# A change to a kernel

A Trainium2 kernel in raw Bass. Each change is traced through the code before it is run; then its result is given, and at the end why.

## The inputs

From the reference program:

~~~python
kernel_name = 'mk_flamingo_gated_d1_seqx_r4_ab7b42'
~~~

The reference program's inputs, by name, type and shape:

~~~text
x: float32 [4, 512, 1024]
ctx_4096: float32 [4, 64, 1024]
mask_BxSxS2_ff0: float32 [4, 512, 64]
g_xattn: float32 [1]
g_ffn: float32 [1]
L0_xattn_wq: float32 [1024, 4096]
L0_xattn_wk: float32 [1024, 1024]
L0_xattn_wv: float32 [1024, 1024]
L0_xattn_wo: float32 [4096, 1024]
L0_ffn_weight: float32 [1024, 1024]
L0_ffn_bias: float32 [1024]
L0_ffn_gate_w: float32 [8, 1024]
L0_ffn_in_channel_scale: float32 [8, 1024]
L0_ffn_out_channel_scale: float32 [8, 1024]
~~~

## The kernel

This version passes the check below. Parts that the changes do not touch are left out, as marked.

~~~python
from contextlib import ExitStack
import concourse.bass as bass
import numpy as np
from concourse import mybir
ALU = mybir.AluOpType
ACT = mybir.ActivationFunctionType
AX = mybir.AxisListType
F32 = mybir.dt.float32
F32R = mybir.dt.float32r
P = 128
B, S, D = 4, 512, 1024
SK = 64
HQ, HKV, DK = 32, 8, 128
E = 8
EPS = 1e-5
T = B * S
KT = D // P
HP = HQ // 2
HALF = DK // 2
TT = S // P
CTX = B * SK
GP = HKV // 2
NLN = T // P
PB = 2
NQ = 4
QW = D // NQ
# ... lines 27 to 32 stand in the diff
        return
    eng.wait_ge(semaphore, count)
def three(pe, out, hi, lo, rhs_hi, rhs_lo, first, last, **kw):
    pe.matmul(out, hi, rhs_hi, start=first, stop=False, **kw)
    pe.matmul(out, hi, rhs_lo, start=False, stop=False, **kw)
    return pe.matmul(out, lo, rhs_hi, start=False, stop=last, **kw)
def prepare(nc, a, scratch, x_hi, x_lo, w_raw, w_hi, w_lo, ident):
    NU = 2 * HKV
    UNITS = NU + 2
    KH = KT // 2
    XB = 3
    with ExitStack() as ctx:
        def sb(name, shape, dt=F32):
            return ctx.enter_context(nc.sbuf_tensor(name, shape, dt))
        def sem(name):
            return ctx.enter_context(nc.semaphore(name))
# ... lines 49 to 52 left out
        x_in = sb("x_in", [P, XB, D])
# ... lines 54 to 76 left out
        w_lo_ready = sem("kw_lo_ready")
# ... lines 78 to 102 left out
        def _(sp):
            def load_unit(n):
                if n >= 4:
                    sp.wait_ge(w_lo_ready, 2 * (n - 3))
# ... lines 107 to 109 left out
            def load_x(i):
                wait(sp, xn_ready, i - XB + 1)
                sp.dma_start(x_in[:, i % XB], a["x"][i * P:(i + 1) * P, :]).then_inc(x_in_sem[i % XB], 16)
            for h in range(2):
                src = a["ctx_t"].rearrange("(k p) t -> p k t", p=P)[:, half(h)]
                sp.dma_start(ctx_raw[:, half(h)], src).then_inc(ctx_in[h], 16)
# ... lines 116 to 154 left out
        def _(act):
# ... lines 156 to 182 left out
            act.dma_start(ident[:], a["ident"]).then_inc(ident_in, 16)
# ... lines 184 to 201 left out
            for i in range(2):
                act.wait_ge(v_stored[i], 32 * HKV // 2)
        @block.gpsimd
        def _(pool):
            def reciprocal_deviation(i):
# ... lines 207 to 211 left out
                nc.gpsimd.tensor_tensor(mean_rstd[at], mean_var[:, i % 2, 0:1], rstd[at], ALU.mult).then_inc(mean_rstd_ready, 1)
                pool.wait_ge(mean_rstd_ready, i + 1)
                nc.gpsimd.tensor_tensor(shift[at], mean_rstd[at], minus_one[:], ALU.mult).then_inc(shift_ready, 1)
# ... lines 215 to 218 left out
            for n in range(UNITS):
                for h in range(2):
                    pool.wait_ge(w_hi_ready, 2 * n + h + 1)
                    nc.gpsimd.tensor_tensor(w_lo[:, n % 2, half(h)], raw(n)[:, half(h)], w_hi[:, n % 2, half(h)].bitcast(F32),
                                            ALU.subtract).then_inc(w_lo_ready, 1)
# ... lines 224 to 226 left out
        def _(dve):
# ... lines 228 to 238 left out
            def rotate(gp):
# ... lines 240 to 245 left out
                nc.vector.tensor_tensor(k_rot[:, 3], k1, sin_k[:], ALU.mult).then_inc(k_read, 1)
# ... lines 247 to 249 left out
            def value_low(g):
                dve.wait_ge(v_hi_ready, g + 1)
                wait(dve, v_stored[g % 2], 32 * (g // 2))
                nc.vector.tensor_tensor(v_lo[:, g % 2], kv_ps[g % 4][:, 0:CTX], v_hi[:, g % 2].bitcast(F32),
                                        ALU.subtract).then_inc(v_lo_ready, 1)
# ... lines 255 to 261 left out
            for h in range(2):
                dve.wait_ge(ctx_hi_ready, h + 1)
                nc.vector.tensor_tensor(ctx_lo[:, half(h)], ctx_raw[:, half(h)], ctx_hi[:, half(h)].bitcast(F32),
                                        ALU.subtract).then_inc(ctx_lo_ready, 1)
            dve.wait_ge(tables_in, 32)
            for n in range(NU + 2):
                if n + 1 < NLN:
                    statistics(n + 1)
                if 0 <= n - 1 < HKV and (n - 1) % 2 == 1:
                    rotate((n - 1) // 2)
                if HKV <= n - 1 < NU:
# ... lines 273 to 279 stand in the diff
        def sb(name, shape, dt=F32):
            return ctx.enter_context(nc.sbuf_tensor(name, shape, dt))
        def ps(name, shape):
            return ctx.enter_context(nc.psum_tensor(name, shape, F32))
        def sem(name):
            return ctx.enter_context(nc.semaphore(name))
        key_raw = sb("key_raw", [P, 2, B, P])
        key_hi = sb("key_hi", [P, 2, B, P], F32R)
        key_lo = sb("key_lo", [P, 2, B, P], F32R)
        cos_q = sb("cos_q", [P, S])
        sin_q = sb("sin_q", [P, S])
# ... lines 291 to 297 left out
        probs = sb("probs", [P, TT, 2, SK])
# ... lines 299 to 310 left out
        w_lo_ready = sem("w_lo_ready")
# ... lines 312 to 315 left out
        q_done = sem("q_done")
# ... lines 317 to 325 left out
        shifted_ready = sem("shifted_ready")
        exps_ready = sem("exps_ready")
        sum_ready = sem("sum_ready")
        inv_ready = sem("inv_ready")
        probs_ready = sem("probs_ready")
# ... lines 331 to 337 stand in the diff
                slot(0, j, False)
            end = HKV - 1 if peel_last else HKV
            with eng.Fori(1, end) as g:
                for j in range(STEPS_G):
                    slot(g, j, False)
            if peel_last:
                for j in range(STEPS_G):
                    slot(HKV - 1, j, True)
            for j in range(STEPS_G, STEPS_G + 3):
                slot(HKV - 1, j, True)
# ... lines 348 to 352 left out
        def _(sp):
            def load_w(hp, c):
                wait(sp, w_lo_ready, 2 * (hp - 2) + c + 1)
                sp.dma_start(w_raw[:, c], a["wq"][bass.ds(hp, 1), c].rearrange("o p k n -> p (o k) n")).then_inc(w_in[c], 16)
            def load_keys(g):
                wait(sp, key_lo_ready, g)
                for c in range(2):
                    for h in range(2):
                        src = scratch["keys"][c].rearrange("(g f) t -> g f t", f=HALF)[bass.ds(g, 1)]
                        sp.dma_start(key_raw[h * HALF:(h + 1) * HALF, c, :, h * SK:(h + 1) * SK],
                                     src.rearrange("o f (b s) -> (o f) b s", b=B)).then_inc(key_in, 16)
# ... lines 364 to 369 stand in the diff
                    load_w(hp, 1)
                if has(g, j, 3):
                    i = (j - 3) % 2
# ... lines 373 to 378 stand in the diff
            sp.dma_start(cos_q[:], a["cos_q"]).then_inc(consts_in, 16)
            sp.dma_start(sin_q[:], a["sin_q"]).then_inc(consts_in, 16)
            sp.dma_start(mask[:], a["mask"]).then_inc(consts_in, 16)
# ... lines 382 to 389 stand in the diff
                b = j % B
                u = STEPS_G * g + j
                hp = 2 * g + j // B
                if b == 0 and ks[0] == 0:
                    wait(pe, w_hi_ready, 2 * (hp - 1) + c + 1)
                    wait(pe, w_lo_ready, 2 * (hp - 1) + c + 1)
                if c == 0 and ks[0] == 0:
                    wait(pe, prod_ready, 2 * u - 2)
                for k in ks:
                    at = (slice(None), k, slice(b * S, (b + 1) * S))
                    last = three(pe, q_ps[2 * (j % 2) + c][:], w_hi[:, c, k, :], w_lo[:, c, k, :], x_hi[at], x_lo[at],
                                 k == 0, k == KT - 1)
                if ks[-1] == KT - 1:
                    last.then_inc(q_done, 1)
# ... lines 404 to 437 left out
        def _(act):
            def split_w(hp, c):
                act.wait_ge(w_in[c], 16 * hp)
                wait(act, q_done, 2 * B * hp - 1 + c)
                nc.scalar.copy(w_hi[:, c], w_raw[:, c]).then_inc(w_hi_ready, 1)
            def slot(g, j, last):
                u = STEPS_G * g + j
                hp = 2 * g + j // B
                if has(g, j, 3):
                    i = (j - 3) % 2
                    act.wait_ge(pt_done, u - 2)
                    wait(act, pt_stored[i], 32 * (4 * g + (j - 3) // 2))
# ... lines 450 to 473 left out
        def _(pool):
            def split_w(hp, c):
                pool.wait_ge(w_hi_ready, 2 * (hp - 1) + c + 1)
                nc.gpsimd.tensor_tensor(w_lo[:, c], w_raw[:, c], w_hi[:, c].bitcast(F32), ALU.subtract).then_inc(w_lo_ready, 1)
            def slot(g, j, last):
# ... lines 479 to 482 left out
                if j == 1:
                    pool.wait_ge(key_hi_ready, g + 1)
                    nc.gpsimd.tensor_tensor(key_lo[:], key_raw[:], key_hi[:].bitcast(F32), ALU.subtract).then_inc(key_lo_ready, 1)
                if has(g, j, 1):
                    for c in range(2):
                        pool.wait_ge(q_hi_ready, 2 * u - 1 + c)
                        nc.gpsimd.tensor_tensor(q_lo[:, c], rot[:, 2 * c], q_hi[:, c].bitcast(F32),
                                                ALU.subtract).then_inc(q_lo_ready, 1)
                if has(g, j, 2):
                    pool.wait_ge(inv_ready, u - 1)
                    wait(pool, pt_done, u - 2)
                    nc.gpsimd.tensor_tensor(probs[:], exps[:], row_inv[:].unsqueeze(3).to_broadcast([P, TT, 2, SK]),
                                            ALU.mult).then_inc(probs_ready, 1)
# ... lines 496 to 499 left out
        def _(dve):
            def slot(g, j, last):
                u = STEPS_G * g + j
                if has(g, j, 1):
                    q1, q2 = q_ps[2 * ((j - 1) % 2)][:], q_ps[2 * ((j - 1) % 2) + 1][:]
                    dve.wait_ge(q_done, 2 * u)
                    wait(dve, q_lo_ready, 2 * u - 2)
                    nc.vector.tensor_tensor(rot[:, 0], q1, cos_q[:], ALU.mult)
                    nc.vector.tensor_tensor(rot[:, 1], q2, sin_q[:], ALU.mult).then_inc(prod_ready, 1)
                    nc.vector.tensor_tensor(rot[:, 2], q2, cos_q[:], ALU.mult)
                    dve.wait_ge(prod_ready, 2 * u - 1)
                    nc.vector.tensor_tensor(rot[:, 0], rot[:, 0], rot[:, 1], ALU.subtract).then_inc(rot_ready, 1)
                    nc.vector.tensor_tensor(rot[:, 3], q1, sin_q[:], ALU.mult).then_inc(prod_ready, 1)
                    dve.wait_ge(prod_ready, 2 * u)
                    nc.vector.tensor_tensor(rot[:, 2], rot[:, 2], rot[:, 3], ALU.add).then_inc(rot_ready, 1)
                if has(g, j, 2):
# ... lines 516 to 523 left out
                    nc.vector.tensor_tensor(shifted[:], shifted[:], row_max[:].unsqueeze(3).to_broadcast([P, TT, 2, SK]),
                                            ALU.subtract).then_inc(shifted_ready, 1)
                if has(g, j, 3):
                    i = (j - 3) % 2
                    dve.wait_ge(pt_hi_ready, u - 2)
                    nc.vector.tensor_tensor(pt_lo[:, i], pt_ps[:], pt_hi[:, i].bitcast(F32), ALU.subtract).then_inc(pt_lo_ready, 1)
                if has(g, j, 2):
                    dve.wait_ge(exps_ready, u - 1)
                    wait(dve, probs_ready, u - 2)
                    nc.vector.tensor_reduce(row_sum[:], exps[:], AX.X, ALU.add).then_inc(sum_ready, 1)
                    dve.wait_ge(sum_ready, u - 1)
                    nc.vector.reciprocal(row_inv[:], row_sum[:]).then_inc(inv_ready, 1)
# ... lines 536 to 542 stand in the diff
        def ps(name, shape):
            return ctx.enter_context(nc.psum_tensor(name, shape, F32))
        def sem(name):
            return ctx.enter_context(nc.semaphore(name))
        NBUF = WO_BUFS
# ... lines 548 to 571 stand in the diff
        vw_hi_ready = sem("vw_hi_ready")
        vw_lo_ready = sem("vw_lo_ready")
        av_done = sem("av_done")
        acc_done = sem("acc_done")
        acc_read = sem("acc_read")
        block = ctx.enter_context(nc.Block())
        def over_quarters(eng, quarter):
            quarter(0, 0, (0, 1))
            with eng.Fori(1, NQ - 1) as q:
                quarter(0, q, (0, q + 1))
            quarter(0, NQ - 1, (1, 0))
            with eng.Fori(0, NQ - 1) as q:
                quarter(1, q, (1, q + 1))
            quarter(1, NQ - 1, None)
        def place(pair, q, hp):
# ... lines 587 to 616 stand in the diff
            sp.dma_start(ahead["attn"][:], attn_block(scratch, 0)).then_inc(ahead["attn_in"], 16)
            for name in ("g_ffn", "row_is_hi", "gate_t"):
                sp.dma_start(ahead[name][:], a[name]).then_inc(ahead["small_in"], 16)
            sp.wait_ge(wo_lo_ready, PAIRS * NQ * HP)
            sp.dma_start(ahead["x"], x_block(a, 0)).then_inc(ahead["x_in"], 16)
        @block.tensor
# ... lines 623 to 628 stand in the diff
                cols = slice(pair * PB * SK, (pair + 1) * PB * SK)
                for h in range(2):
                    last = three(pe, vw_ps[i][:, h, :], vt_hi[:, g, cols], vt_lo[:, g, cols],
                                 wo_hi[:, i, h, :], wo_lo[:, i, h, :], True, True)
                last.then_inc(vw_done, 1)
            def probs_times(pair, q, hp):
                n, i = place(pair, q, hp), hp % NBUF
                pe.wait_ge(vw_hi_ready, n + 1)
                pe.wait_ge(vw_lo_ready, n + 1)
                pe.wait_ge(p_in[hp], 32 * (pair + 1))
                for bank in range(NACC):
                    d, b = bank // PB, bank % PB
                    if hp == 0:
                        wait(pe, acc_read, NACC * (pair * NQ + q - 1) + bank + 1)
                    last = three(pe, acc_ps[bank][:], vw_hi[:, i, b, d * P:(d + 1) * P], vw_lo[:, i, b, d * P:(d + 1) * P],
                                 p_hi[:, hp, b * S:(b + 1) * S], p_lo[:, hp, b * S:(b + 1) * S], hp == 0, hp == HP - 1)
                    if hp == HP - 1 and bank < NACC - 1:
                        last.then_inc(acc_done, 1)
                last.then_inc(av_done, 1)
            def quarter(pair, q, following):
                for hp in range(HP):
                    if hp + VW_AHEAD < HP:
                        values_wo(pair, q, hp + VW_AHEAD)
# ... lines 652 to 658 stand in the diff
        @block.scalar
        def _(act):
            def split_wo(pair, q, hp):
                n, i = place(pair, q, hp), hp % NBUF
                act.wait_ge(wo_in[i], 16 * ((pair * NQ + q) * (HP // NBUF) + hp // NBUF + 1))
                wait(act, vw_done, n - NBUF + 1)
                nc.scalar.copy(wo_hi[:, i], wo_raw[:, i]).then_inc(wo_hi_ready, 1)
            def split_vw(pair, q, hp):
                n, i = place(pair, q, hp), hp % NBUF
                act.wait_ge(vw_done, n + 1)
                wait(act, av_done, n - NBUF + 1)
                for b in range(PB):
                    for h in range(2):
                        done = nc.scalar.copy(vw_hi[h * SK:(h + 1) * SK, i, b, :], vw_ps[i][b * SK:(b + 1) * SK, h, :])
                done.then_inc(vw_hi_ready, 1)
            def quarter(pair, q, following):
                for hp in range(HP):
                    for ahead, split in ((VW_AHEAD, split_vw), (WO_AHEAD, split_wo)):
                        if hp + ahead < HP:
                            split(pair, q, hp + ahead)
                        elif following is not None:
                            split(*following, hp + ahead - HP)
                wait(act, attn_stored, 16 * (pair * NQ + q))
                for bank in range(NACC):
                    if bank < NACC - 1:
                        act.wait_ge(acc_done, (NACC - 1) * (pair * NQ + q) + bank + 1)
                    else:
                        act.wait_ge(av_done, HP * (pair * NQ + q + 1))
                    nc.scalar.activation(attn_sb[:, bank // PB, bank % PB, :], acc_ps[bank][:], ACT.Copy,
# ... lines 688 to 694 stand in the diff
            for hp in range(NBUF):
                split_wo(0, 0, hp)
            for hp in range(VW_AHEAD):
                split_vw(0, 0, hp)
            for hp in range(NBUF, WO_AHEAD):
                split_wo(0, 0, hp)
            over_quarters(act, quarter)
        @block.gpsimd
        def _(pool):
            for pair in range(PAIRS):
                with pool.Fori(0, NQ) as q:
                    for hp in range(HP):
                        i = hp % NBUF
                        pool.wait_ge(wo_hi_ready, place(pair, q, hp) + 1)
                        nc.gpsimd.tensor_tensor(wo_lo[:, i], wo_raw[:, i], wo_hi[:, i].bitcast(F32),
                                                ALU.subtract).then_inc(wo_lo_ready, 1)
        @block.vector
        def _(dve):
            for pair in range(PAIRS):
                with dve.Fori(0, NQ) as q:
                    for hp in range(HP):
                        i = hp % NBUF
                        dve.wait_ge(vw_hi_ready, place(pair, q, hp) + 1)
                        for b in range(PB):
                            for h in range(2):
                                at = (slice(h * SK, (h + 1) * SK), i, b)
                                done = nc.vector.tensor_tensor(vw_lo[at], vw_ps[i][b * SK:(b + 1) * SK, h, :],
                                                               vw_hi[at].bitcast(F32), ALU.subtract)
                        done.then_inc(vw_lo_ready, 1)
# ... lines 724 to 727 left out
def feed(nc, a, scratch, ident, out, attn_stored, ahead):
    NT = BT // P
    NC = NT * 2
    HW = D // 2
    NW = 4
    STEPS = NC * KT
    WBUF = 3
    with ExitStack() as ctx:
        def sb(name, shape, dt=F32):
            return ctx.enter_context(nc.sbuf_tensor(name, shape, dt))
        def ps(name, shape):
            return ctx.enter_context(nc.psum_tensor(name, shape, F32))
        def sem(name):
            return ctx.enter_context(nc.semaphore(name))
        attn_in_sb, x_in_sb, gate, row_is_hi, gate_w = (ahead[name] for name in ("attn", "x", "g_ffn", "row_is_hi", "gate_t"))
        attn_in, x_in, small_in = ahead["attn_in"], ahead["x_in"], ahead["small_in"]
        w_raw = sb("ffn_w_raw", [P, WBUF, D])
        w_sign = sb("w_sign", [P, KT, D], F32R)
        bias = sb("bias", [P, D])
        scale_raw = sb("scale_raw", [R, 2, D])
        tanh_gate = sb("tanh_gate_f", [P, 1])
        scale_hi = sb("scale_hi", [R, 2, D], F32R)
        scale_lo = sb("scale_lo", [R, 2, D])
        scale_stack = sb("scale_stack", [P, 2, D], F32R)
        zeros = sb("zeros", [P, 1])
        x1 = sb("x1", [P, 2, NT, D])
        x1b = sb("x1b", [P, 2, NT, D])
        x1n = sb("x1n", [P, NT, D])
        x1n_t = sb("x1n_t", [P, KT, BT])
        xs = sb("xs", [P, KT, BT])
        xs_hi = sb("xs_hi", [P, 2, KT, BT], F32R)
# ... lines 759 to 765 stand in the diff
        rstd = sb("ffn_rstd", [P, NT])
        shift = sb("ffn_shift", [P, NT])
        minus_half = sb("ffn_minus_half", [P, NT])
        minus_one = sb("ffn_minus_one", [P, NT])
        logits_t = sb("logits_t", [E, BT])
        r_max = sb("r_max", [P, NT])
        r_exp = sb("r_exp", [P, NT, E])
        r_sum = sb("r_sum", [P, NT])
        r_inv = sb("r_inv", [P, NT])
        routing = sb("routing", [P, NT, E])
        r_stack = sb("r_stack", [P, NT, 4, E], F32R)
        r_stack_t = sb("r_stack_t", [P, 2, BT], F32R)
        wk = [ps(f"wk{i}", [P, 512]) for i in range(NW)]
        f_ps = [ps(f"f_ps{i}", [P, HW]) for i in range(2)]
        o_ps = ps("o_ps", [P, HW])
        r_ps = ps("r_ps", [P, 512])
        scales_in = sem("scales_in")
        bias_in = sem("bias_in")
# ... lines 784 to 794 stand in the diff
        ta_done = sem("ta_done")
        x1_ready = sem("x1_ready")
        stats_ready = sem("ffn_stats_ready")
        mean_ready = sem("ffn_mean_ready")
        var_ready = sem("ffn_var_ready")
# ... lines 800 to 828 left out
        y_stored = [sem(f"y_stored{i}") for i in range(NC)]
# ... lines 830 to 833 left out
        def _(sp):
            def load(i):
                wait(sp, ta_done, i)
                sp.dma_start(attn_in_sb[:], attn_block(scratch, i)).then_inc(attn_in, 16)
                wait(sp, x1_ready, i)
                sp.dma_start(x_in_sb, x_block(a, i)).then_inc(x_in, 16)
            def slot(i, j):
                if has(i, -2):
                    load(i + 2)
                if has(i, 1):
                    for c in range(NC):
                        sp.wait_ge(y_ready, NC * (i - 1) + c + 1)
                        dst = out.rearrange("(i n p) (h w) -> i n h p w", p=P, n=NT, h=2)[bass.ds(i - 1, 1), c // 2, c % 2]
                        sp.dma_start(dst.rearrange("o p w -> (o p) w"), y[:, c]).then_inc(y_stored[c], 16)
            def load_weights(ks):
                for k in ks:
                    wait(sp, sign_ready, k - WBUF + 1)
                    sp.dma_start(w_raw[:, k % WBUF], a["weight_t"][k * P:(k + 1) * P, :]).then_inc(w_in[k % WBUF], 16)
# ... lines 852 to 854 left out
            sp.wait_ge(attn_stored, 16 * B // PB * NQ)
# ... lines 856 to 865 left out
        def _(pe):
            def products(i, j, steps):
                for step in steps:
                    c, k = step // KT, step % KT
                    t, h = c // 2, c % 2
                    if k == 0:
                        wait(pe, os_copied, NC * i + c)
                        pe.matmul(o_ps[:], r_stack_t[:, j, t * P:(t + 1) * P], scale_stack[:, 1, h * HW:(h + 1) * HW],
                                  start=True, stop=True).then_inc(os_done, 1)
                        wait(pe, y_part_ready, NC * i + c - 1)
# ... lines 876 to 958 left out
        def _(act):
# ... lines 960 to 963 left out
            def normalise(i, j):
                act.wait_ge(shift_ready, i + 1)
                wait(act, tb_done, i)
                for t in range(NT):
                    done = nc.scalar.activation(x1n[:, t], x1[:, j, t], ACT.Identity, bias=shift[:, t:t + 1], scale=rstd[:, t:t + 1])
                done.then_inc(x1n_ready, 1)
# ... lines 970 to 973 left out
            def sign(k):
                act.wait_ge(w_in[k % WBUF], 16 * (k // WBUF + 1))
                nc.scalar.activation(w_sign[:, k, :], w_raw[:, k % WBUF], ACT.Sign).then_inc(sign_ready, 1)
            def slot(i, j):
                if has(i, 0):
                    act.wait_ge(tb_done, i + 1)
                    for m in range(NW):
                        done = nc.scalar.copy(x1n_t[:, 2 * m:2 * m + 2, :], wk[m][:].rearrange("p (k t) -> p k t", k=2))
                    done.then_inc(x1n_t_ready, 1)
# ... lines 983 to 987 left out
                if has(i, 0):
                    act.wait_ge(logits_done, i + 1)
                    wait(act, lt_done, i)
                    nc.scalar.copy(logits_t[:], r_ps[0:E, 0:BT]).then_inc(logits_copied, 1)
# ... lines 992 to 995 left out
                if has(i, 0):
                    act.wait_ge(rt_done, i + 1)
                    wait(act, os_done, NC * (i - 1))
                    nc.scalar.copy(r_stack_t[0:R, j, :], r_ps[0:R, 0:BT]).then_inc(r_stack_t_ready, 1)
                    wait(act, f_done, NC * (i - 1))
# ... lines 1001 to 1011 left out
            act.dma_start(scale_raw[:], a["scales"]).then_inc(scales_in, 16)
            act.wait_ge(small_in, 48)
            nc.scalar.activation(tanh_gate[:], gate[:], ACT.Tanh).then_inc(gate_ready, 1)
# ... lines 1015 to 1025 left out
        def _(pool):
            def add(i, j, c):
                t, h = c // 2, c % 2
                pool.wait_ge(y_part_ready, NC * i + c + 1)
                pool.wait_ge(x1b_ready, i + 1)
                wait(pool, y_stored[c], 16 * i)
                nc.gpsimd.tensor_tensor(y[:, c], y_part[:, c % 2], x1b[:, j, t, h * HW:(h + 1) * HW], ALU.add).then_inc(y_ready, 1)
            def slot(i, j):
                if has(i, 0):
                    wait(pool, y_ready, NC * (i - 1))
                    pool.wait_ge(x1_ready, i + 1)
                    nc.gpsimd.tensor_tensor(x1b[:, j], x1[:, j], bias[:].unsqueeze(1).to_broadcast([P, NT, D]), ALU.add).then_inc(x1b_ready, 1)
                if has(i, 1):
                    add(i - 1, 1 - j, 0)
                if has(i, -1):
# ... lines 1041 to 1044 left out
                    nc.gpsimd.tensor_tensor(shift[:], mean_var[:, :, 0], rstd[:], ALU.mult).then_inc(mean_scaled, 1)
                    pool.wait_ge(mean_scaled, i + 2)
                    nc.gpsimd.tensor_tensor(shift[:], shift[:], minus_one[:], ALU.mult).then_inc(shift_ready, 1)
                if has(i, 1):
                    for c in range(1, NC):
                        add(i - 1, 1 - j, c)
            nc.gpsimd.memset(minus_one[:], -1.0)
            nc.gpsimd.memset(minus_half[:], -0.5).then_inc(half_ready, 1)
            pool.wait_ge(half_ready, 1)
# ... lines 1054 to 1059 stand in the diff
                slot(2 * g + 1, 1)
            for i in range(NB - 2, NB + 1):
                slot(i, i % 2)
        @block.vector
        def _(dve):
            def scaled(i, c):
                dve.wait_ge(f_done, NC * i + c + 1)
                dve.wait_ge(os_copied, NC * i + c + 1)
                wait(dve, y_ready, NC * i + c - 1)
                nc.vector.tensor_tensor(y_part[:, c % 2], f_ps[c % 2][:], out_scale[:, c % 2], ALU.mult).then_inc(y_part_ready, 1)
            def residual(i, j):
                dve.wait_ge(ta_done, i + 1)
                dve.wait_ge(x_in, 16 * (i + 1))
                wait(dve, x1n_ready, i - 1)
                wait(dve, x1b_ready, i - 1)
                for t in range(NT):
                    for h in range(2):
                        at = (slice(None), t, slice(h * HW, (h + 1) * HW))
                        done = nc.vector.tensor_tensor(x1[:, j][at], wk[2 * t + h][:], x_in_sb[at], ALU.add)
                done.then_inc(x1_ready, 1)
                dve.wait_ge(x1_ready, i + 1)
                for t in range(NT):
                    for h in range(2):
                        done = nc.vector.bn_stats(stats[:, t, h, :], x1[:, j, t, h * HW:(h + 1) * HW])
                done.then_inc(stats_ready, 1)
            def slot(i, j):
# ... lines 1086 to 1091 left out
                if has(i, -1):
                    for t in range(NT):
                        done = nc.vector.bn_aggr(mean_var[:, t, :], stats[:, t])
                    done.then_inc(mean_ready, 1)
                    dve.wait_ge(mean_ready, i + 2)
                    nc.vector.tensor_scalar(var_eps[:], mean_var[:, :, 1], EPS, None, ALU.add).then_inc(var_ready, 1)
                if has(i, 0):
# ... lines 1099 to 1102 left out
                    nc.vector.tensor_tensor(routing[:], logits, r_max[:].unsqueeze(2).to_broadcast([P, NT, E]),
                                            ALU.subtract).then_inc(r_shift_ready, 1)
# ... lines 1105 to 1109 left out
                    nc.vector.tensor_tensor(routing[:], r_exp[:], r_inv[:].unsqueeze(2).to_broadcast([P, NT, E]),
                                            ALU.mult).then_inc(routing_ready, 1)
                    dve.wait_ge(routing_ready, i + 1)
                    wait(dve, rt_done, i)
                    nc.vector.tensor_copy(r_stack[:, :, 0:2, :], routing[:].unsqueeze(2).to_broadcast([P, NT, 2, E])).then_inc(r_hi_ready, 1)
                    dve.wait_ge(r_hi_ready, i + 1)
                    for n in range(2):
                        done = nc.vector.tensor_tensor(r_stack[:, :, 2 + n, :], routing[:], r_stack[:, :, 0, :].bitcast(F32), ALU.subtract)
                    done.then_inc(r_stack_ready, 1)
                if has(i, 1):
                    scaled(i - 1, 1)
                if has(i, 0):
                    def low(m):
                        dve.wait_ge(xs_hi_ready, NW * i + m + 1)
                        at = (slice(None), slice(2 * m, 2 * m + 2))
                        nc.vector.tensor_tensor(xs_lo[:, j][at], xs[at], xs_hi[:, j][at].bitcast(F32), ALU.subtract).then_inc(xs_lo_ready, 1)
                    dve.wait_ge(is_done, i + 1)
                    wait(dve, xs_lo_ready, NW * i)
                    for m in range(NW):
                        at = (slice(None), slice(2 * m, 2 * m + 2))
                        nc.vector.tensor_tensor(xs[at], wk[m][:].rearrange("p (k t) -> p k t", k=2), x1n_t[at], ALU.mult).then_inc(xs_ready, 1)
                        if m >= 1:
                            low(m - 1)
                    low(NW - 1)
                if has(i, 1):
# ... lines 1135 to 1159 stand in the diff
                nc.vector.tensor_scalar(bias[:], bias[:], tanh_gate[:, 0:1], None, ALU.mult).then_inc(bias_ready, 1)
            zero()
            slot(-1, 1)
            stack_scales()
            slot(0, 0)
# ... lines 1165 to 1170 left out
_OUT = ((B, S, D), "float32")
def build(nc, a, out):
    scratch = {
        "keys": nc.dram_tensor("keys_scratch", (2, HKV * HALF, CTX), F32, kind="Internal").ap(),
        "values": nc.dram_tensor("values_scratch", (2, HKV, P, CTX), F32, kind="Internal").ap(),
# ... lines 1176 to 1196 stand in the diff
    angle = np.arange(S, dtype=np.float32)[:, None] * inv_freq.astype(np.float32)[None, :]
    cos = np.concatenate([np.cos(angle).T] * 2, 0).astype(np.float32)
    sin = np.concatenate([np.sin(angle).T] * 2, 0).astype(np.float32)
    scale = np.float32(1.0) / np.sqrt(np.float32(DK))
    row = np.arange(4 * E)
    is_hi = np.stack([row // E % 2 == 0, row // E % 2 == 1], 1).astype(np.float32)
    return {
        "row_is_hi": is_hi,
        "ident": np.eye(P, dtype=np.float32), "cos_q": cos, "sin_q": sin,
        "cos_k": np.tile(cos[:, :SK] * scale, (1, B)), "sin_k": np.tile(sin[:, :SK] * scale, (1, B)),
# ... lines 1207 to 1238 left out
~~~

## The check

Each version is built for the chip and then run in the instruction-level simulator with its race detector on. The run must end, and the outputs must be finite and agree with the reference within bounds. A version can fail by a data race, a semaphore race, a deadlock, NaN or inf, wrong values, a read of memory that it has not written, or a refusal by the build. The simulator fills memory that was never written with NaN and refuses most reads of bytes that still belong to an earlier tile. The race detector takes semaphore waits and drains, with what follows from them, as order. Queue order serves between TensorE's matmuls and transposes, except in the row-tile case below; on another engine it does not order a compute instruction's write after an earlier compute instruction's read, whatever the distance. It also counts as data races, when nothing orders them, two engines on one PSUM bank and 32-partition quadrant, reads included; two matmuls from different row tiles of one tiling mode into one bank and quadrant; and two Pool instructions in which different Q7 cores both read or both write the same 16 partitions, the cores being counted from each operand's start partition. A wait on an engine's compute instruction covers its earlier compute instructions. Most reads of SBUF or PSUM bytes last written under another tensor's name are refused, padding included.

## Change 1, to the kernel above

~~~diff
--- before.py
+++ after.py
@@ -27,6 +27,7 @@
 BT = 256
 NB = T // BT
 WO_BUFS = 4
+EARLY_P = 5
 R = 4 * E
 def wait(eng, semaphore, count):
     if isinstance(count, int) and count <= 0:
@@ -273,7 +274,14 @@
                     value_low(n - 1 - HKV)
                 if n >= 2:
                     turned_low(n - 2)
-def attend(nc, a, scratch, x_hi, x_lo, w_raw, w_hi, w_lo, ident):
+def load_wo(sp, a, wo_raw, wo_in, q, hp):
+    return sp.dma_start(wo_raw[:, hp % WO_BUFS], a["wo"][bass.ds(q, 1), hp].rearrange("o p h n -> p (o h) n")
+                        ).then_inc(wo_in[hp % WO_BUFS], 16)
+def load_probs(sp, scratch, p_hi, p_lo, p_in, pair, hp):
+    for n, part in enumerate((p_hi, p_lo)):
+        src = scratch["probs"][n, hp, :, pair * PB * S:(pair + 1) * PB * S]
+        sp.dma_start(part[:, hp].bitcast(F32), src).then_inc(p_in[hp], 16)
+def attend(nc, a, scratch, x_hi, x_lo, w_raw, w_hi, w_lo, ident, following):
     STEPS_G = 2 * B
     STEPS = HKV * STEPS_G
     with ExitStack() as ctx:
@@ -331,7 +339,7 @@
         pt_done = sem("pt_done")
         pt_hi_ready = sem("pt_hi_ready")
         pt_lo_ready = sem("pt_lo_ready")
-        pt_stored = [sem(f"pt_stored{i}") for i in range(2)]
+        pt_stored = following["pt_stored"]
         block = ctx.enter_context(nc.Block())
         def over_key_heads(eng, slot, peel_last):
             for j in range(STEPS_G):
@@ -364,6 +372,10 @@
             def slot(g, j, last):
                 if j == 2 and not last:
                     load_keys(g + 1)
+                if last and j == STEPS_G - 1:
+                    sp.wait_ge(w_lo_ready, 2 * (HP - 1))
+                    for hp in range(WO_BUFS):
+                        load_wo(sp, a, following["wo_raw"], following["wo_in"], 0, hp)
                 if j % B == 1 and not (last and j >= B):
                     hp = 2 * g + j // B + 1
                     load_w(hp, 0)
@@ -373,6 +385,12 @@
                     hp, b = 2 * g + (j - 3) // B, (j - 3) % B
                     wait(sp, pt_hi_ready, STEPS_G * g + j - 2)
                     wait(sp, pt_lo_ready, STEPS_G * g + j - 2)
+                    if last and j == STEPS_G + 2:
+                        sp.wait_ge(q_done, 2 * STEPS)
+                        for first in range(EARLY_P):
+                            for parity in range(2):
+                                sp.wait_ge(pt_stored[parity], 32 * (2 * first + 1))
+                            load_probs(sp, scratch, following["p_hi"], following["p_lo"], following["p_in"], 0, first)
                     for n, part in enumerate((pt_hi, pt_lo)):
                         dst = scratch["probs"][n][bass.ds(hp, 1), :, b * S:(b + 1) * S].rearrange("o p t -> (o p) t")
                         sp.dma_start(dst, part[:, i].bitcast(F32)).then_inc(pt_stored[i], 16)
@@ -382,8 +400,6 @@
             sp.wait_ge(key_zeroed, 1)
             load_keys(0)
             over_key_heads(sp, slot, True)
-            for i in range(2):
-                sp.wait_ge(pt_stored[i], 32 * STEPS // 2)
         @block.tensor
         def _(pe):
             def queries(g, j, c, ks):
@@ -536,7 +552,7 @@
             nc.vector.memset(key_raw[:], 0.0).then_inc(key_zeroed, 1)
             dve.wait_ge(consts_in, 48)
             over_key_heads(dve, slot, False)
-def project(nc, a, scratch, wo_raw, attn_stored, ahead):
+def project(nc, a, scratch, early, wo_hi, wo_lo, attn_stored, ahead):
     with ExitStack() as ctx:
         def sb(name, shape, dt=F32):
             return ctx.enter_context(nc.sbuf_tensor(name, shape, dt))
@@ -548,24 +564,20 @@
         VW_AHEAD, WO_AHEAD = 2, 5
         NACC = QW // P * PB
         PAIRS = B // PB
-        p_hi = sb("p_hi", [P, HP, PB * S], F32R)
-        p_lo = sb("p_lo", [P, HP, PB * S], F32R)
+        p_hi, p_lo, wo_raw = early["p_hi"], early["p_lo"], early["wo_raw"]
         vt_hi = sb("vt_hi", [P, HKV, CTX], F32R)
         vt_lo = sb("vt_lo", [P, HKV, CTX], F32R)
-        wo_hi = sb("wo_hi", [P, NBUF, 2, QW], F32R)
-        wo_lo = sb("wo_lo", [P, NBUF, 2, QW], F32R)
         vw_hi = sb("vw_hi", [P, NBUF, PB, QW], F32R)
         vw_lo = sb("vw_lo", [P, NBUF, PB, QW], F32R)
-        attn_sb = sb("attn_sb", [P, QW // P, PB, S])
+        attn_sb = ahead["y"][:].rearrange("p (d b) t -> p d b t", b=PB)
         gate = sb("gate_x", [P, 1])
         tanh_gate = sb("tanh_gate_x", [P, 1])
         vw_ps = [ps(f"vw_ps{i}", [P, 2, QW]) for i in range(NBUF)]
         acc_ps = [ps(f"acc_ps{i}", [P, S]) for i in range(NACC)]
         gate_in = sem("gate_x_in")
         gate_ready = sem("gate_x_ready")
-        vt_in = sem("vt_in")
-        p_in = [sem(f"p_in{h}") for h in range(HP)]
-        wo_in = [sem(f"wo_in{i}") for i in range(NBUF)]
+        vt_in = [sem(f"vt_in{g}") for g in range(HKV)]
+        p_in, wo_in, pt_stored = early["p_in"], early["wo_in"], early["pt_stored"]
         wo_hi_ready = sem("wo_hi_ready")
         wo_lo_ready = sem("wo_lo_ready")
         vw_done = sem("vw_done")
@@ -587,30 +599,36 @@
             return (pair * NQ + q) * HP + hp
         @block.sync
         def _(sp):
-            def load_probs(pair, hp):
-                wait(sp, av_done, place(pair - 1, NQ - 1, hp) + 1)
-                for n, part in enumerate((p_hi, p_lo)):
-                    src = scratch["probs"][n, hp, :, pair * PB * S:(pair + 1) * PB * S]
-                    sp.dma_start(part[:, hp].bitcast(F32), src).then_inc(p_in[hp], 16)
-            def quarter(pair, q, before=(), after=()):
+            def load_values(g):
+                for n, part in enumerate((vt_hi, vt_lo)):
+                    sp.dma_start(part[:, g].bitcast(F32), scratch["values"][n, g]).then_inc(vt_in[g], 16)
+            def replace_probs(hp):
+                sp.wait_ge(av_done, place(0, NQ - 1, hp) + 1)
+                load_probs(sp, scratch, p_hi, p_lo, p_in, 1, hp)
+            def quarter(pair, q, after=()):
                 for hp in range(HP):
-                    if hp in before:
-                        load_probs(pair, hp)
                     wait(sp, wo_lo_ready, place(pair, q, hp) - NBUF + 1)
-                    sp.dma_start(wo_raw[:, hp % NBUF], a["wo"][bass.ds(q, 1), hp].rearrange("o p h n -> p (o h) n")
-                                 ).then_inc(wo_in[hp % NBUF], 16)
-                    for later in after:
-                        if later[0] == hp:
-                            load_probs(*later[1:])
-            sp.dma_start(vt_hi[:].bitcast(F32), scratch["values"][0].rearrange("g p t -> p g t")).then_inc(vt_in, 16)
-            sp.dma_start(vt_lo[:].bitcast(F32), scratch["values"][1].rearrange("g p t -> p g t")).then_inc(vt_in, 16)
+                    load_wo(sp, a, wo_raw, wo_in, q, hp)
+                    if hp in after:
+                        replace_probs(after[hp])
+            load_values(0)
             sp.dma_start(gate[:], a["g_xattn"]).then_inc(gate_in, 16)
-            LAG = 6
-            quarter(0, 0, before=range(HP))
+            for hp in range(HP):
+                if hp % 2 == 0 and hp // 2 + 1 < HKV:
+                    load_values(hp // 2 + 1)
+                if hp == HP - 2:
+                    for i in range(2):
+                        sp.wait_ge(pt_stored[i], 32 * HP * B // 2)
+                if hp >= EARLY_P:
+                    load_probs(sp, scratch, p_hi, p_lo, p_in, 0, hp)
+                if hp >= NBUF:
+                    sp.wait_ge(wo_lo_ready, hp - NBUF + 1)
+                    load_wo(sp, a, wo_raw, wo_in, 0, hp)
+            LAG = 8
             with sp.Fori(1, NQ - 1) as q:
                 quarter(0, q)
-            quarter(0, NQ - 1, after=[(hp + LAG, 1, hp) for hp in range(HP - LAG)])
-            quarter(1, 0, after=[(hp - HP + LAG, 1, hp) for hp in range(HP - LAG, HP)])
+            quarter(0, NQ - 1, after={hp + LAG: hp for hp in range(HP - LAG)})
+            quarter(1, 0, after={hp - HP + LAG: hp for hp in range(HP - LAG, HP)})
             with sp.Fori(1, NQ) as q:
                 quarter(1, q)
             sp.wait_ge(attn_stored, 16 * NQ)
@@ -623,6 +641,8 @@
         def _(pe):
             def values_wo(pair, q, hp):
                 n, i, g = place(pair, q, hp), hp % NBUF, hp // 2
+                if isinstance(n, int) and n < HP and n % 2 == 0:
+                    pe.wait_ge(vt_in[g], 32)
                 pe.wait_ge(wo_hi_ready, n + 1)
                 pe.wait_ge(wo_lo_ready, n + 1)
                 wait(pe, vw_lo_ready, n - NBUF + 1)
@@ -652,7 +672,6 @@
                     elif following is not None:
                         values_wo(*following, hp + VW_AHEAD - HP)
                     probs_times(pair, q, hp)
-            pe.wait_ge(vt_in, 32)
             for hp in range(VW_AHEAD):
                 values_wo(0, 0, hp)
             over_quarters(pe, quarter)
@@ -688,7 +707,7 @@
                                          scale=tanh_gate[:, 0:1]).then_inc(acc_read, 1)
                 act.wait_ge(acc_read, NACC * (pair * NQ + q + 1))
                 dst = scratch["attn"].rearrange("(q d p) t -> q p d t", p=P, d=QW // P)[bass.ds(q, 1), :, :, pair * PB * S:(pair + 1) * PB * S]
-                act.dma_start(dst.rearrange("o p d t -> p (o d) t"), attn_sb[:].rearrange("p d b t -> p d (b t)")).then_inc(attn_stored, 16)
+                act.dma_start(dst.rearrange("o p d t -> p (o d) t"), attn_sb.rearrange("p d b t -> p d (b t)")).then_inc(attn_stored, 16)
             act.wait_ge(gate_in, 16)
             nc.scalar.activation(tanh_gate[:], gate[:], ACT.Tanh).then_inc(gate_ready, 1)
             act.wait_ge(gate_ready, 1)
@@ -759,7 +778,7 @@
         xs_lo = sb("xs_lo", [P, 2, KT, BT], F32R)
         out_scale = sb("out_scale_sb", [P, 2, HW])
         y_part = sb("y_part", [P, 2, HW])
-        y = sb("y", [P, NC, HW])
+        y = ahead["y"]
         stats = sb("ffn_stats", [P, NT, 2, 6])
         mean_var = sb("ffn_mean_var", [P, NT, 2])
         var_eps = sb("ffn_var_eps", [P, NT])
@@ -784,11 +803,8 @@
         w_in = [sem(f"ffn_w_in{i}") for i in range(WBUF)]
         sign_ready = sem("sign_ready")
         gate_ready = sem("gate_f_ready")
-        zeros_ready = sem("zeros_ready")
-        rows_zeroed = sem("rows_zeroed")
-        scales_gated = sem("scales_gated")
-        scale_hi_ready = sem("scale_hi_ready")
-        scale_lo_ready = sem("scale_lo_ready")
+        zeroed = sem("zeroed")
+        scales_step = sem("scales_step")
         stack_ready = sem("stack_ready")
         bias_ready = sem("bias_ready")
         half_ready = sem("ffn_half_ready")
@@ -1054,6 +1070,7 @@
             slot(-1, 1)
             pool.wait_ge(bias_ready, 1)
             slot(0, 0)
+            pool.wait_ge(attn_stored, 16 * B // PB * NQ)
             slot(1, 1)
             with pool.Fori(1, NB // 2 - 1) as g:
                 slot(2 * g, 0)
@@ -1135,25 +1152,25 @@
                     scaled(i - 1, 2)
                     scaled(i - 1, 3)
             def zero():
-                nc.vector.memset(zeros[:], 0.0).then_inc(zeros_ready, 1)
-                dve.wait_ge(zeros_ready, 1)
+                nc.vector.memset(zeros[:], 0.0).then_inc(zeroed, 1)
+                dve.wait_ge(zeroed, 1)
                 for n in range(2):
                     nc.vector.tensor_copy(scale_stack[:, n], zeros[:, 0:1].to_broadcast([P, D]))
                     done = nc.vector.tensor_copy(r_stack_t[:, n], zeros[:, 0:1].to_broadcast([P, BT]))
-                done.then_inc(rows_zeroed, 1)
+                done.then_inc(zeroed, 1)
             def stack_scales():
                 dve.wait_ge(scales_in, 16)
                 dve.wait_ge(small_in, 48)
                 dve.wait_ge(gate_ready, 1)
-                nc.vector.tensor_scalar(scale_raw[:, 1], scale_raw[:, 1], tanh_gate[0:R, 0:1], None, ALU.mult).then_inc(scales_gated, 1)
-                dve.wait_ge(scales_gated, 1)
-                nc.vector.tensor_copy(scale_hi[:], scale_raw[:]).then_inc(scale_hi_ready, 1)
-                dve.wait_ge(scale_hi_ready, 1)
-                nc.vector.tensor_tensor(scale_lo[:], scale_raw[:], scale_hi[:].bitcast(F32), ALU.subtract).then_inc(scale_lo_ready, 1)
-                dve.wait_ge(scale_lo_ready, 1)
-                nc.vector.tensor_scalar(scale_lo[:], scale_lo[:], row_is_hi[:, 1:2], None, ALU.mult).then_inc(scale_lo_ready, 1)
-                dve.wait_ge(scale_lo_ready, 2)
-                dve.wait_ge(rows_zeroed, 1)
+                nc.vector.tensor_scalar(scale_raw[:, 1], scale_raw[:, 1], tanh_gate[0:R, 0:1], None, ALU.mult).then_inc(scales_step, 1)
+                dve.wait_ge(scales_step, 1)
+                nc.vector.tensor_copy(scale_hi[:], scale_raw[:]).then_inc(scales_step, 1)
+                dve.wait_ge(scales_step, 2)
+                nc.vector.tensor_tensor(scale_lo[:], scale_raw[:], scale_hi[:].bitcast(F32), ALU.subtract).then_inc(scales_step, 1)
+                dve.wait_ge(scales_step, 3)
+                nc.vector.tensor_scalar(scale_lo[:], scale_lo[:], row_is_hi[:, 1:2], None, ALU.mult).then_inc(scales_step, 1)
+                dve.wait_ge(scales_step, 4)
+                dve.wait_ge(zeroed, 2)
                 nc.vector.scalar_tensor_tensor(out=scale_stack[0:R], in0=scale_hi[:].bitcast(F32), scalar=row_is_hi[:, 0:1], in1=scale_lo[:],
                                                op0=ALU.mult, op1=ALU.add).then_inc(stack_ready, 1)
                 dve.wait_ge(bias_in, 16)
@@ -1176,21 +1193,28 @@
         "probs": nc.dram_tensor("probs_scratch", (2, HP, P, T), F32, kind="Internal").ap(),
         "attn": nc.dram_tensor("attn_scratch", (D, T), F32, kind="Internal").ap(),
     }
-    with ExitStack() as ctx:
-        ident = ctx.enter_context(nc.sbuf_tensor("ident", [P, P], F32))
-        with nc.sbuf_tensor("x_hi", [P, KT, T], F32R) as x_hi, nc.sbuf_tensor("x_lo", [P, KT, T], F32R) as x_lo:
-            with nc.sbuf_tensor("w_raw", [P, 2, KT, P], F32) as w_raw, nc.sbuf_tensor("w_hi", [P, 2, KT, P], F32R) as w_hi, \
-                    nc.sbuf_tensor("w_lo", [P, 2, KT, P], F32R) as w_lo:
-                prepare(nc, a, scratch, x_hi, x_lo, w_raw, w_hi, w_lo, ident)
-                attend(nc, a, scratch, x_hi, x_lo, w_raw, w_hi, w_lo, ident)
-        wo_raw = ctx.enter_context(nc.sbuf_tensor("wo_raw", [P, WO_BUFS, 2, QW], F32))
-        ahead = {name: ctx.enter_context(nc.sbuf_tensor(f"ahead_{name}", shape, F32)) for name, shape in (
-            ("attn", [P, KT, BT]), ("g_ffn", [P, 1]), ("row_is_hi", [R, 2]), ("gate_t", [P, KT, E]))}
-        ahead["x"] = wo_raw[:].rearrange("p i h n -> p (i h n)").rearrange("p (n d) -> p n d", d=D)
-        for name in ("attn_in", "x_in", "small_in"):
-            ahead[name] = ctx.enter_context(nc.semaphore(name))
-        attn_stored = ctx.enter_context(nc.semaphore("attn_stored"))
-        project(nc, a, scratch, wo_raw, attn_stored, ahead)
+    with ExitStack() as kept:
+        ident = kept.enter_context(nc.sbuf_tensor("ident", [P, P], F32))
+        w_raw = kept.enter_context(nc.sbuf_tensor("w_raw", [P, 2, KT, P], F32))
+        with ExitStack() as until_feed:
+            x_hi, x_lo = (until_feed.enter_context(nc.sbuf_tensor(name, [P, KT, T], F32R, side="right")) for name in ("x_hi", "x_lo"))
+            w_hi, w_lo = (until_feed.enter_context(nc.sbuf_tensor(name, [P, 2, KT, P], F32R, side="right")) for name in ("w_hi", "w_lo"))
+            prepare(nc, a, scratch, x_hi, x_lo, w_raw, w_hi, w_lo, ident)
+            def as_wo(w):
+                return w[:].rearrange("p c k n -> p (c k n)").rearrange("p (i h n) -> p i h n", i=WO_BUFS, h=2)
+            def as_probs(x):
+                return x[:].rearrange("p k (h t) -> p (k h) t", t=PB * S)
+            early = {"p_hi": as_probs(x_hi), "p_lo": as_probs(x_lo), "wo_raw": as_wo(w_raw)}
+            for name, count in (("p_in", HP), ("wo_in", WO_BUFS), ("pt_stored", 2)):
+                early[name] = [kept.enter_context(nc.semaphore(f"{name}{i}")) for i in range(count)]
+            attend(nc, a, scratch, x_hi, x_lo, w_raw, w_hi, w_lo, ident, early)
+            ahead = {name: kept.enter_context(nc.sbuf_tensor(f"ahead_{name}", shape, F32)) for name, shape in (
+                ("attn", [P, KT, BT]), ("y", [P, BT // P * 2, D // 2]), ("g_ffn", [P, 1]), ("row_is_hi", [R, 2]), ("gate_t", [P, KT, E]))}
+            ahead["x"] = w_raw[:].rearrange("p c k n -> p (c k n)").rearrange("p (n d) -> p n d", d=D)
+            for name in ("attn_in", "x_in", "small_in"):
+                ahead[name] = kept.enter_context(nc.semaphore(name))
+            attn_stored = kept.enter_context(nc.semaphore("attn_stored"))
+            project(nc, a, scratch, early, as_wo(w_hi), as_wo(w_lo), attn_stored, ahead)
         feed(nc, a, scratch, ident, out, attn_stored, ahead)
 def constants():
     inv_freq = (np.float32(1.0) / np.float32(10000.0) ** (np.arange(0, DK, 2, dtype=np.float32) / np.float32(DK)))
~~~

### Trace

1. The diff, hunk by hunk.
 - `EARLY_P = 5` is added.
 - Helpers `load_wo` and `load_probs` are added; `attend` takes `following`.
 - `pt_stored` becomes a pair of semaphores that outlive `attend`.
 - The SP slot in `attend` loads wo slots 0 to 3 into `w_raw` at j = 7. At j = 10 it loads probabilities 0 to 4 into `x_hi`/`x_lo`.
 - SP's two closing waits on `pt_stored` at `32 * STEPS // 2` are removed.
 - `project`: `p_hi`/`p_lo` are views of `x_hi`/`x_lo`, `wo_hi`/`wo_lo` are views of `w_hi`/`w_lo`, and `attn_sb` is a view of `y`. `vt_in` is one semaphore per g.
 - The SP schedule changes: `load_values`, `replace_probs`, LAG 8, and a `pt_stored` wait at hp = 14.
 - PE waits `vt_in[g]` inside `values_wo`.
 - `feed`: `y` comes from `ahead`; `zeroed` and `scales_step` replace five semaphores; Pool gains an `attn_stored` wait.
 - `build`: x and w_hi/w_lo are on the right side, kept through `project`; w_raw is kept longer.

2. View shapes. `w_raw` holds 2·8·128 = 2048 words, equal to 4·2·256 for wo and 2·1024 for `ahead["x"]`. `x_hi` holds 8·2048 = 16384 words, equal to 16·1024, so `as_probs` gives 16 rows indexed by hp. `y` is [128, 4, 512], giving d = 2, b = 2, t = 512. All agree with their uses.

3. Can the early wo loads overwrite `w_raw` in use? The splits run over hp 1 to 15, two each, so `w_lo_ready` ends at 30. SP waits `2 * (HP - 1)` = 30. Pool's last subtraction follows `w_hi_ready`, so ScalarE's reads are covered too. The last `load_w` is hp = 15 and is consumed by then. This closes on `sp.wait_ge(w_lo_ready, 2 * (HP - 1))`.

4. Can the early probability loads overwrite x while PE reads it? `q_done` rises by 2 in each of 64 steps; SP waits 128. After that no queries remain.
 For the DRAM source, hp `first` needs b = 0 (parity 0) and b = 1 (parity 1). Each parity gains 64 per hp, so 64·first + 32 = `32 * (2 * first + 1)`. For first = 4 that is 288. ScalarE's wait on the same semaphore before it refills `pt_hi[:, i]` leaves one hi/lo pair in flight per parity, so the count is not filled by a later store. Ordered.

5. Probabilities 5 to 15 are loaded in `project`, with the full wait only at hp = 14. At j = 9 and j = 10 ScalarE waits 32·(28+3) = 992 on each parity, so 31 stores per parity have landed, steps 0 to 61. hp = 13 is steps 52 to 55. hp = 15 with b = 0, 1 is steps 60 and 61. The DRAM contents are ready. Steps 62 and 63 are the only stores that can be in flight when `attend` ends; no printed wait inside `attend` reaches 1024 any more.

6. What did the removed waits also protect? Stores 62 and 63 read `pt_hi[:, 0]`, `pt_lo[:, 0]`, `pt_hi[:, 1]` and `pt_lo[:, 1]`. Those buffers are `attend`'s own, released at its end; only the semaphores were moved outwards. Does `project` write the bytes?
 The left side holds ident 0.5 KiB and w_raw 8 KiB. The right side holds 64 + 64 + 8 + 8 = 144 KiB. About 208 KiB is usable by the Trainium skill's SBUF page, so about 55.5 KiB is left for either function.
 Offsets below count from the end of `w_raw`. In `attend`, keys take 0 to 12 KiB and cos/sin 12 to 16; everything later, pt included, starts at 16 or above.
 In `project`, `ahead` attn and y take 0 to 16, the small ones about 0.3, vt_hi/vt_lo 16.3 to 32.3, and vw_hi/vw_lo 32.3 to 48.3.
 The declarations of pt are left out. From their use they are [P, 2, S], 4 KiB each. With mask 4, rot 8, q_hi/q_lo 8, scores_t 2, and shifted, exps and probs 6, they would lie near 44 to 52. To miss `project` wholly they would have to start beyond 48.3 and end beyond 56.3, which exceeds the room. Some overlap with vt or vw therefore follows, assuming ordinary stacking.

7. Is there order between those reads and the new writes? If the overlap is vw: `vw_lo` n = 0 is written by DVE after `vw_hi_ready` 1, from ScalarE after `vw_done` 1, from PE after wo and `vt_in[0]` ≥ 32. `vt_in[0]` is raised by the `load_values(0)` DMAs. None of these waits on `pt_stored`. SP's wait for 32·16·4/2 = 1024 comes at hp = 14. Before it SP issues wo loads for hp 4 to 13, so all four vw slots can be written first. If the overlap is vt, `load_values(0)` writes follow the stores directly with no wait.
 The block's end drains engines; that does not show these SP stores complete.

8. Could the SP queue supply the order? The Trainium skill's DMA page says that when a later descriptor completes on one queue of one SDMA engine, an earlier one has finished reading. That would help the vw case on the chip, since both transfers use 128 partitions. The check takes semaphore waits and drains as order, and no wait names the stores. The vt case has no later completion between the read and the write. This point leaves some doubt, not a closure.

9. The other places.
 - `wo_hi` over `w_hi`: PE's last reads are in `attend`, and the engines meet at the block's end.
 - SP in quarter (0, 0): `load_wo(4)` waits `wo_lo_ready` 1, which needs only slot 0. `load_values(g)` is issued at hp = 2g - 2, before it is needed. No cycle.
 - `replace_probs(hp)` at load hp + 8 waits `av_done` 48 + hp + 1; PE needs values only two ahead, already loaded. At (1, 0) load 7, hp = 15 waits 64; PE needs n up to 65 while wo is loaded to n = 71. Closes.
 - `vt_in[g]` has two DMAs and one wait of 32 for each g.

10. `feed`. `attn_sb` and `y` share bytes; Pool's first y write is in `slot(1, 1)`, after its wait for 16·4//2·4 = 128. `zeroed` reaches 1 then 2, and the waits are 1 and 2. `scales_step` runs 1 to 4 with each step waiting for the one before. `ahead["x"]` over w_raw is loaded after `wo_lo_ready` reaches 128. These close.

11. Weighing. Values, counts and progress hold. The one fault found is that stores 62 and 63 still read pt buffers that `project` reuses, with the `pt_stored` wait placed after the first vt and vw writes. It does not depend on values and would be met early in `project`. The doubt is the unprinted placement and whether the SP queue's read order is credited. The forecast is a data race.

Verdict before the run: it fails with a data race (chance of passing: 39 in 100).

### Result

The version passed the check.

## Why change 1 passed

A near version failed with a data race:

~~~text
RaceCondition: Single-core race (core 0)
WRITE(w_sign) without proper synchronization with prior op READ(attn_sb) that updates attn_stored to 128, but this WRITE only waited on attn_stored >= 112. The prior op is SDMA packets on HWDGE queue of Activation (qActDynamicHW) engines 0,1,2,3,4,5,6,7,8,9,10,11,12,13,14,15 (#34 on engine 0).
Prior Instruction I-7746 : ACT DMACopy wait:S[acc_read]>=32 out=[dt.float32@attn_scratch_set+1573888:[[2048, 128], [262144, 2], [1, 1024]]] in=[dt.float32@attn_sb_set:[[2048, 128], [1024, 2], [1, 1024]]] queue=qActDynamicHW mode=Copy oob_is_err=True cce_op=AluOpType.bypass single_packet=False ant_dge_precooked=True  update:S[attn_stored]+=16
[cut]
~~~

From that version to this one (the hunks that bear on the fault; 2 others are left out):

~~~diff
--- before.py
+++ after.py
@@ -570,5 +570,5 @@
         vw_hi = sb("vw_hi", [P, NBUF, PB, QW], F32R)
         vw_lo = sb("vw_lo", [P, NBUF, PB, QW], F32R)
-        attn_sb = sb("attn_sb", [P, QW // P, PB, S])
+        attn_sb = ahead["y"][:].rearrange("p (d b) t -> p d b t", b=PB)
         gate = sb("gate_x", [P, 1])
         tanh_gate = sb("tanh_gate_x", [P, 1])
@@ -708,5 +708,5 @@
                 act.wait_ge(acc_read, NACC * (pair * NQ + q + 1))
                 dst = scratch["attn"].rearrange("(q d p) t -> q p d t", p=P, d=QW // P)[bass.ds(q, 1), :, :, pair * PB * S:(pair + 1) * PB * S]
-                act.dma_start(dst.rearrange("o p d t -> p (o d) t"), attn_sb[:].rearrange("p d b t -> p d (b t)")).then_inc(attn_stored, 16)
+                act.dma_start(dst.rearrange("o p d t -> p (o d) t"), attn_sb.rearrange("p d b t -> p d (b t)")).then_inc(attn_stored, 16)
             act.wait_ge(gate_in, 16)
             nc.scalar.activation(tanh_gate[:], gate[:], ACT.Tanh).then_inc(gate_ready, 1)
@@ -779,5 +779,5 @@
         out_scale = sb("out_scale_sb", [P, 2, HW])
         y_part = sb("y_part", [P, 2, HW])
-        y = sb("y", [P, NC, HW])
+        y = ahead["y"]
         stats = sb("ffn_stats", [P, NT, 2, 6])
         mean_var = sb("ffn_mean_var", [P, NT, 2])
@@ -1074,4 +1071,5 @@
             pool.wait_ge(bias_ready, 1)
             slot(0, 0)
+            pool.wait_ge(attn_stored, 16 * B // PB * NQ)
             slot(1, 1)
             with pool.Fori(1, NB // 2 - 1) as g:
@@ -1212,5 +1210,5 @@
             attend(nc, a, scratch, x_hi, x_lo, w_raw, w_hi, w_lo, ident, early)
             ahead = {name: kept.enter_context(nc.sbuf_tensor(f"ahead_{name}", shape, F32)) for name, shape in (
-                ("attn", [P, KT, BT]), ("g_ffn", [P, 1]), ("row_is_hi", [R, 2]), ("gate_t", [P, KT, E]))}
+                ("attn", [P, KT, BT]), ("y", [P, BT // P * 2, D // 2]), ("g_ffn", [P, 1]), ("row_is_hi", [R, 2]), ("gate_t", [P, KT, E]))}
             ahead["x"] = w_raw[:].rearrange("p c k n -> p (c k n)").rearrange("p (n d) -> p n d", d=D)
             for name in ("attn_in", "x_in", "small_in"):
~~~

The place most exposed is the last attention store, which can still be reading its source when `project` ends. ScalarE's last `wait(act, attn_stored, 16 * (pair * NQ + q))` asks for 16·7 = 112, while the store raises the semaphore to 128.

In the near version `attn_sb` belonged to `project`, and `w_sign` in `feed` reused its bytes. The message names that pair and both counts. The `w_in` wait before the sign write covers an SP load, whereas the store is on the Activation queue.

Now `attn_sb` is a view of `ahead["y"]`, kept through `feed`, so `w_sign` cannot take those bytes. The first new write to `y` is Pool's `add` in `slot(1, 1)`, and that slot stands directly behind `pool.wait_ge(attn_stored, 16 * B // PB * NQ)`, which is 128. The message points to the rule: reuse must be ordered after the store's reads, and a wait for the full count does that.

The last two `pt` stores are likely safe otherwise. By the trace's estimate their buffers lie partly under `vw_lo`. Its first write follows `vw_hi_ready`, `vw_done` and `pe.wait_ge(vt_in[g], 32)`. Those value loads follow the stores on SP's queue, and both kinds span 128 partitions. The Trainium skill's DMA page says a later descriptor's completion means an earlier one on that queue of the same SDMA engine has finished reading. The placement is not printed, and no message shows that the checker credits this.

On a chip. No chip run of this version is shown, and a pass in the simulator leaves that open.

The trace in hindsight. The forecast was wrong. Step 8 set aside the rule that likely closes its own suspicion: "The check takes semaphore waits and drains as order, and no wait names the stores." It assumed that a wait must name the store itself. The printed chain from `vw_lo` back to `vt_in[0]` waits on loads issued later on the same SP queue, and only the stores' reads had to be finished.

Step 8 also kept the `vt` case alive, although step 6 had put `pt` near 44 to 52 KiB, against 16.3 to 32.3 for `vt` and 40.3 to 48.3 for `vw_lo`. Step 6's argument proved an overlap of some kind, not an unordered one, and step 11 then treated it as met early. A `pt` race was not reported in the passing version.

Step 10 did close the `attn_sb` and `y` reuse with the right line and the right 128. It did not ask what a `project`-local buffer would have met in `feed`.

To carry over. When a closing wait on a DMA is removed and its source bytes are reused, trace the new writer back to the DMA completion it depends on: a later load on the same queue and SDMA engines shows that the earlier reads finished, while one on another queue does not. Where no such chain exists, and the new writer is not itself a later DMA on the same queue and SDMA engines, keep the bytes of an SP or Activation DMA alive until a wait for the full count.
